# A change to a kernel

A Trainium2 kernel in raw Bass. Each change is traced through the code before it is run; then its result is given, and at the end why.

## The inputs

From the reference program:

~~~python
kernel_name = 'mk_gnn_ffn_d2_gnn_r8_6d3f58'
~~~

The reference program's inputs, by name, type and shape:

~~~text
x: float32 [1250, 512]
src: int32 [41250]
dst: int32 [41250]
edge_attr_512: float32 [41250, 512]
L0_gnn_Wm: float32 [512, 512]
L0_gnn_bm: float32 [512]
L0_gnn_Wu: float32 [512, 1024]
L0_gnn_bu: float32 [512]
L0_gnn_gamma: float32 [512]
L0_gnn_beta: float32 [512]
L0_ffn_router_w: float32 [8, 512]
L0_ffn_w1_all: float32 [8, 256, 512]
L0_ffn_b1_all: float32 [8, 256]
L0_ffn_w2_all: float32 [8, 512, 256]
L0_ffn_b2_all: float32 [8, 512]
L1_gnn_eps: float32 []
L1_gnn_W1: float32 [512, 1024]
L1_gnn_b1: float32 [1024]
L1_gnn_g1: float32 [1024]
L1_gnn_be1: float32 [1024]
L1_gnn_W2: float32 [1024, 512]
L1_gnn_b2: float32 [512]
L1_gnn_g2: float32 [512]
L1_gnn_be2: float32 [512]
L1_ffn_gfc1_w: float32 [512, 512]
L1_ffn_gfc1_b: float32 [512]
L1_ffn_gfc2_w: float32 [8, 512]
L1_ffn_gfc2_b: float32 [8]
L1_ffn_W1: float32 [256, 512]
L1_ffn_b1: float32 [256]
L1_ffn_W2: float32 [512, 256]
L1_ffn_b2: float32 [512]
L1_ffn_ln_g: float32 [512]
L1_ffn_ln_b: float32 [512]
L1_ffn_tv_W1: float32 [8, 256, 512]
L1_ffn_tv_b1: float32 [8, 256]
L1_ffn_tv_W2: float32 [8, 512, 256]
L1_ffn_tv_b2: float32 [8, 512]
L1_ffn_tv_ln_g: float32 [8, 512]
L1_ffn_tv_ln_b: float32 [8, 512]
~~~

## The kernel

This version passes the check below. Parts that the changes do not touch are left out, as marked.

~~~python
from contextlib import ExitStack
import concourse.bass as bass
from concourse import mybir
F32 = mybir.dt.float32
F32R = mybir.dt.float32r
F16 = mybir.dt.float16
BF16 = mybir.dt.bfloat16
I32 = mybir.dt.int32
U32 = mybir.dt.uint32
ALU = mybir.AluOpType
ACT = mybir.ActivationFunctionType
AX = mybir.AxisListType.X
P = 128
NODES, D, EDGES = 1250, 512, 41250
TILES, TP = 10, 125
KT = D // P
GROUP = 4
GROUPS = -(-EDGES // (GROUP * P))
CHUNKS = GROUPS * GROUP
EXPERTS, FF = 8, 256
HID = 1024
EPS = 1e-5
MERGE = 0.03
COLS = [(0, 417), (417, 417), (834, 416)]
NC3 = len(COLS)
BANKS = 8
VEC = {}
# ... lines 28 to 32 left out
NVEC = _at
# ... lines 34 to 61 left out
def norm_calls():
    calls = [("h0", t) for t in range(TILES)]
    for t in range(TILES):
        calls += [("update", t), ("x1", t)]
    calls += [("x2", t) for t in range(TILES)] + [("up", h) for h in range(8)] + [("down", h) for h in range(KT)]
    calls += [("x3", t) for t in range(TILES)] + [("y", t) for t in range(TILES)]
    return {call: n for n, call in enumerate(calls)}
def gnn_ffn_kernel(nc, a, out):
    job_number = psum_jobs()
    norm_number = norm_calls()
    with ExitStack() as ctx:
        def sb(name, shape, dt=F32):
            return ctx.enter_context(nc.sbuf_tensor(name, shape, dt))
        def sem(name):
            return ctx.enter_context(nc.semaphore(name))
        XR = sb("X", [P, TILES * D])
        H = sb("H", [TP, TILES, D])
        HT = sb("HT", [P, KT, NODES])
        AT = sb("AT", [P, TILES * NODES])
        U = sb("U", [P, 8 * NODES])
        W = sb("W", [P, 8192])
        rows = sb("rows", [TP, 3, D])
        hi = sb("hi", [P, GROUP, D], F32R)
        lo = sb("lo", [P, GROUP, D], F32R)
        dst_hot_r = sb("dst_hot_r", [P, GROUP, P], F32R)
        ident = sb("ident", [P, P])
        vec = sb("vec", [P, NVEC])
        small = sb("small", [P, 208])
        rng = sb("rng", [2, 16], I32)
        AT3 = AT[0:TP, :].rearrange("p (s n) -> p s n", s=TILES)
        def view(region, at, parts, *shape):
            n = 1
            for s in shape:
                n *= s
            v = region[0:parts, at:at + n]
            if len(shape) == 2:
                return v.rearrange("p (a b) -> p a b", a=shape[0])
            return v
        X = view(XR, 0, TP, TILES, D)
        ZT = view(U, 0, P, KT, NODES)
        UP = KT * NODES
        a_row = view(U, UP, TP, NODES)
        s_row = view(U, UP + 1250, TP, D)
        edge_rows = view(XR, 0, P, GROUP, D)
        src_hot = XR[:, 2048:4548].bitcast(BF16).rearrange("p (s n) -> p s n", s=GROUP)
        iota = U[:, UP + 3012:UP + 3637].bitcast(F16)
        dst_hot = U[:, UP + 1800:UP + 2056].bitcast(BF16).rearrange("p (s n) -> p s n", s=GROUP)
        dst_f = view(U, UP + 3766, P, CHUNKS)
        src_f = view(U, UP + 4090, P, CHUNKS)
        ge = U[:, UP + 4414:UP + 4738].bitcast(BF16).rearrange("p (s n) -> p s n", s=2)
        idx = U[:, 0:2 * CHUNKS].bitcast(I32)
        first_g = view(U, 700, TILES, CHUNKS)
        last_g = view(U, 1100, TILES, CHUNKS)
        hit = view(U, 1500, TILES, CHUNKS)
        sign = U[:, 1900:1900 + 11].bitcast(BF16)
        aggT = view(U, UP, P, KT, NODES)
        degB = view(W, 6144, P, NODES)
        recB = view(XR, 0, P, NODES)
        hidden = [view(U, s * 2 * NODES, P, 2, NODES) for s in range(2)]
        gateT = view(U, 0, EXPERTS, NODES)
        gate = view(U, UP + 2100, TP, TILES, EXPERTS)
        probs = view(U, UP + 2200, TP, TILES, EXPERTS)
        top_v = view(U, UP + 2300, TP, TILES, EXPERTS)
        top_i = U[0:TP, UP + 2400:UP + 2480].bitcast(U32).rearrange("p (t e) -> p t e", t=TILES)
        top_f = view(U, UP + 2500, TP, TILES, EXPERTS)
        pick = view(U, UP + 2600, TP, TILES, EXPERTS)
        pick2 = view(U, UP + 2700, TP, TILES, EXPERTS)
        iota8 = sb("iota8", [TP, EXPERTS])
        rtmp = view(U, UP + 2810, TP, TILES)
        rsum = view(U, UP + 2820, TP, TILES)
        rw = view(U, UP + 2840, TP, 2, TILES)
        moe_b2 = view(U, UP + 3200, EXPERTS, D)
        router_w = sb("router_w", [P, KT, EXPERTS])
        UT = view(U, 0, P, 8, NODES)
        eyeps = view(U, UP + 3900, TP, TP)
        w_msg = view(W, 0, P, KT, D)
        w_upd = view(W, 2048, P, 8, D)
# ... lines 139 to 156 left out
        psum = [ctx.enter_context(nc.psum_tensor(f"psum{b}", [P, 512], F32)) for b in range(BANKS)]
# ... lines 158 to 183 left out
        def Q(t):
            return job_number[t]
        idx_in, x_in, vec_in, wmsg_in, wupd_in, rows_in = (sem(n) for n in (
            "idx_in", "x_in", "vec_in", "wmsg_in", "wupd_in", "rows_in"))
# ... lines 188 to 196 left out
        rows_landed = [sem(f"edge_rows_landed{j}") for j in range(GROUP)]
        hi_ready = [sem(f"hi_ready{j}") for j in range(GROUP)]
        lo_ready = [sem(f"lo_ready{j}") for j in range(GROUP)]
        hot_ready = [sem(f"hot_ready{j}") for j in range(GROUP)]
        chunk_done = [sem(f"chunk_done{j}") for j in range(GROUP)]
        dst_ready = [sem(f"dst_ready{j}") for j in range(GROUP)]
        a_copied, s_copied, a_T, s_T, aT_copied, sT_copied = (
            [sem(f"{n}{p}") for p in range(2)] for n in ("a_copied", "s_copied", "a_T", "s_T", "aT_copied", "sT_copied"))
        bank_full = [sem(f"bank_full{b}") for b in range(BANKS)]
        bank_free = [sem(f"bank_free{b}") for b in range(BANKS)]
# ... lines 207 to 212 left out
        h1_ready, pair_b1_set = sem("h1_ready"), sem("pair_b1_set")
        logits_in, exp_done, gate_ready = sem("logits_in"), sem("exp_done"), sem("gate_ready")
        diag_done, xh_done, bias_done = sem("diag_done"), sem("xh_done"), sem("bias_done")
        h2_ready, h3_ready = sem("h2_ready"), sem("h3_ready")
        up_norm, up_done = sem("up_norm"), sem("up_done")
        down_norm, down_done = sem("down_norm"), sem("down_done")
        gsum_done, ghm_ready, g_ready = sem("gsum_done"), sem("ghm_ready"), sem("g_ready")
        w1m_ready, w2m_ready, out_ready, stored = (sem(n) for n in (
            "w1m_ready", "w2m_ready", "out_ready", "stored"))
        class Groups:
            def __init__(self, eng, one_tile):
                self.eng = eng
                self.done = eng.alloc_register("groups_done")
                self.first, self.end = eng.alloc_register("first"), eng.alloc_register("end")
                eng.wait_ge(rng_ready, 1)
                eng.reg_mov(self.done, 0)
                self.load(0)
                one_tile(self, 0, 0, 0)
                with eng.Fori(0, TILES // 2 - 1) as i:
                    one_tile(self, i * 2 + 1, 1, i)
                    one_tile(self, i * 2 + 2, 0, i + 1)
                one_tile(self, TILES - 1, 1, TILES // 2 - 1)
            def load(self, t):
                self.eng.reg_load(self.first, rng[0:1, bass.ds(t, 1)])
                self.eng.reg_load(self.end, rng[1:2, bass.ds(t, 1)])
            def walk(self, t, group, after_group0=None):
                eng = self.eng
                first = eng.snap(self.first, min_val=0, max_val=GROUPS - 3)
                end = eng.snap(self.end, min_val=3, max_val=GROUPS)
                def one(index, which):
                    group(index, eng.snap(self.done, min_val=0, max_val=GROUPS * TILES), which)
                    eng.reg_add(self.done, self.done, 1)
                one(first, 0)
                if after_group0:
                    after_group0()
                one(first + 1, 1)
                with eng.Fori(first + 2, end) as index:
                    one(index, None)
                if not isinstance(t, int) or t < TILES - 1:
                    self.load(t + 1)
        def full(eng, job, loops=0):
            n = Q(job)
            eng.wait_ge(bank_full[n % BANKS], loops + (n // BANKS + 1))
        def emptied(eng, job):
            n = Q(job)
            eng.wait_ge(bank_free[n % BANKS], n // BANKS + 1)
        def bank(job):
            return psum[Q(job) % BANKS]
        def frees(ins, job):
            ins.then_inc(bank_free[Q(job) % BANKS], 1)
        def tile(ap, t):
            return ap[:, :, t * TP:(t + 1) * TP]
        block = ctx.enter_context(nc.Block())
        @block.sync
        def _(sp):
            sp.dma_start(idx, a["edges"]).then_inc(idx_in, 16)
            for t in range(TILES):
                sp.dma_start(H[:, t, :], a["x"][t * TP:(t + 1) * TP, :]).then_inc(x_in, 16)
            sp.dma_start(vec[:, :], a["vec"]).then_inc(vec_in, 16)
            sp.dma_start(eps_in, a["eps"].broadcast_to([TP, 1])).then_inc(vec_in, 16)
            sp.dma_start(router_w[:, :, :], a["router_w"]).then_inc(landed["router_w"], 16)
            sp.dma_start(w_msg, a["w_msg"]).then_inc(wmsg_in, 16)
            sp.dma_start(w_upd, a["w_upd"]).then_inc(wupd_in, 16)
            for r in range(3):
                sp.dma_start(rows[:, r, :], a["rows"][r:r + 1, :].broadcast_to([TP, D])).then_inc(rows_in, 16)
            def load_tile(groups, t, p, u):
                def group(index, n, which):
                    for j in range(GROUP):
                        sp.wait_ge(hi_ready[j], n)
                        sp.wait_ge(lo_ready[j], n)
                        sp.dma_start(edge_rows[:, j, :],
                                     a["edge_attr"][bass.ds(index * (GROUP * P) + j * P, P), :])\
                          .then_inc(rows_landed[j], 16)
                groups.walk(t, group)
            Groups(sp, load_tile)
            sp.wait_ge(agg_ready, NC3 * KT)
            for t in range(TILES):
                sp.dma_start(X[:, t, :], a["x"][t * TP:(t + 1) * TP, :]).then_inc(x_in, 16)
            full(sp, ("update", TILES - 1))
            for s in range(2):
                sp.dma_start(moe_w1[s], a["moe_w1"][s]).then_inc(moe_in[s], 16)
                sp.dma_start(moe_w2[s], a["moe_w2"][s]).then_inc(moe_in[s], 16)
            sp.dma_start(w1, a["w1"]).then_inc(landed["w1"], 16)
            sp.dma_start(moe_b2, a["moe_b2"]).then_inc(landed["moe_b2"], 16)
            with sp.Fori(0, EXPERTS // 2 - 1) as pair:
                for s in range(2):
                    full(sp, ("moe_out", s, TILES - 1), loops=pair * 4)
                    sp.dma_start(moe_w1[s], a["moe_w1"][bass.ds(pair * 2 + (2 + s), 1), :, :, :].rearrange("e p k f -> p (e k) f"))\
                      .then_inc(moe_in[s], 16)
                    sp.dma_start(moe_w2[s], a["moe_w2"][bass.ds(pair * 2 + (2 + s), 1), :, :, :].rearrange("e p k f -> p (e k) f"))\
                      .then_inc(moe_in[s], 16)
            full(sp, ("moe_out", EXPERTS - 1, TILES - 1))
            sp.dma_start(w2, a["w2"]).then_inc(landed["w2"], 16)
            full(sp, ("gin", NC3 - 1, KT - 1))
            sp.dma_start(gfc1, a["gfc1"]).then_inc(landed["tv_w1"], 16)
            sp.dma_start(tv_w1, a["tv_w1"]).then_inc(landed["tv_w1"], 16)
            sp.dma_start(ffn_w1, a["ffn_w1"]).then_inc(landed["tv_w1"], 16)
            sp.dma_start(ffn_w2, a["ffn_w2"]).then_inc(landed["tv_w1"], 16)
            full(sp, ("down", KT - 1, NC3 - 1))
            sp.dma_start(tv_rows, a["tv_rows"]).then_inc(landed["ffn_small"], 16)
            sp.dma_start(gfc2, a["gfc2"]).then_inc(landed["ffn_small"], 16)
            sp.dma_start(gfc2_b, a["gfc2_b"]).then_inc(landed["ffn_small"], 16)
            sp.dma_start(tv_w2, a["tv_w2"]).then_inc(landed["tv_w2"], 16)
            for t in range(TILES):
                sp.wait_ge(out_ready, t + 1)
                sp.dma_start(out[t * TP:(t + 1) * TP, :], X[:, t, :]).then_inc(stored, 16)
            sp.wait_ge(stored, 16 * TILES)
        @block.gpsimd
        def _(pl):
            pl.memset(ident[:, :], 0.0).then_inc(pool, 1)
            pl.memset(minus_half, -0.5).then_inc(pool, 1)
            pl.wait_ge(pool, 2)
            pl.affine_select(out=ident[:, :], in_=ident[:, :], compare_op=ALU.not_equal, fill=1.0, base=0,
                             pattern=[[-1, P]], channel_multiplier=1).then_inc(consts, 1)
            pl.iota(iota[:, :], pattern=[[1, NODES]], base=0, channel_multiplier=0,
                    allow_small_or_imprecise_dtypes=True).then_inc(consts, 1)
            pl.iota(first_g, pattern=[[-1, GROUPS], [0, GROUP]], base=GROUPS, channel_multiplier=0,
                    allow_small_or_imprecise_dtypes=True).then_inc(consts, 1)
            pl.iota(last_g, pattern=[[1, GROUPS], [0, GROUP]], base=1, channel_multiplier=0,
                    allow_small_or_imprecise_dtypes=True).then_inc(consts, 1)
            pl.iota(iota8[:, :], pattern=[[1, EXPERTS]], base=0, channel_multiplier=0,
                    allow_small_or_imprecise_dtypes=True).then_inc(consts, 1)
            pl.wait_ge(vec_in, 32)
            pl.tensor_scalar(eps1, eps_in, 1.0, None, ALU.add).then_inc(pool, 1)
            def inv_std(name, i):
                pl.wait_ge(var_ready, norm_number[name, i] + 1)
                if name in ("up", "down"):
                    o, v = ch_rstd, ch_ve
                else:
                    o, v = ln_rs[:, i:i + 1], ln_ve[:, i:i + 1]
                pl.tensor_tensor(o, v, minus_half[0:v.shape[0], :], ALU.pow).then_inc(inv_std_ready, 1)
            for t in range(TILES):
                inv_std("h0", t)
            def rest_tile(groups, t, p, u):
                def group(index, n, which):
                    for j in range(0, GROUP, 2):
                        pl.wait_ge(chunk_done[j], n)
                        pl.wait_ge(hi_ready[j], n + 1)
                        pl.tensor_tensor(lo[:, j, :], edge_rows[:, j, :], hi[:, j, :].bitcast(F32),
                                         ALU.subtract).then_inc(lo_ready[j], 1)
                groups.walk(t, group)
            Groups(pl, rest_tile)
            for t in range(TILES):
                inv_std("update", t)
                inv_std("x1", t)
            full(pl, ("update", TILES - 1))
            pl.wait_ge(pool, 3)
            pl.tensor_scalar(eyeps, ident[0:TP, 0:TP], eps1, None, ALU.mult).then_inc(pool, 1)
            pl.wait_ge(pool, 4)
            for t in range(TILES):
                d = AT3[:, t, t * TP:(t + 1) * TP]
                pl.tensor_tensor(d, d, eyeps, ALU.add).then_inc(diag_done, 1)
            for t in range(TILES):
                inv_std("x2", t)
            for t in range(TILES):
                pl.wait_ge(h2_ready, t + 1)
                pl.tensor_tensor(X[:, t, :], X[:, t, :], H[:, t, :], ALU.add).then_inc(xh_done, 1)
            for name, n_out in (("up", 8), ("down", KT), ("x3", TILES)):
                for h in range(n_out):
                    inv_std(name, h)
            emptied(pl, ("rows", 0))
            emptied(pl, ("rows", 2))
            for t in range(TILES):
                pl.wait_ge(h3_ready, t + 1)
                emptied(pl, ("h3_T", t))
                pl.tensor_tensor(H[:, t, :], H[:, t, :], rows[:, 0, :], ALU.add).then_inc(bias_done, 1)
                pl.tensor_tensor(X[:, t, :], X[:, t, :], rows[:, 2, :], ALU.add).then_inc(bias_done, 1)
            for t in range(TILES):
                inv_std("y", t)
        @block.scalar
        def _(ac):
            ac.wait_ge(vec_in, 32)
            for t in range(TILES):
                ac.wait_ge(h0_T, t + 1)
                nc.scalar.activation(tile(HT, t), psum[4 + t % 4][:, 0:KT * TP].rearrange("p (k n) -> p k n", k=KT),
                                     ACT.Copy).then_inc(h0_copied, 1)
            def copy_counts(q, p, u, t):
                c, w = COLS[q]
                nc.scalar.activation(a_row[:, c:c + w], psum[4 * p + 1 + q][0:TP, 0:w], ACT.Copy,
                                     accum_out=degp[:, q, bass.ds(t, 1)]).then_inc(a_copied[p], 1)
            def copy_counts_T(q, p, u, t):
                s = min(4, TILES - 4 * q)
                nc.scalar.activation(AT3[:, 4 * q:4 * q + s, bass.ds(t * TP, TP)],
                                     psum[4 * p + 1 + q][0:TP, 0:s * TP].rearrange("p (s n) -> p s n", s=s),
                                     ACT.Copy).then_inc(aT_copied[p], 1)
            def split_tile(groups, t, p, u):
                before = not (isinstance(t, int) and t == 0)
                bp, bu = 1 - p, (u if p else u - 1)
                prev = t - 1
                def group(index, n, which):
                    for j in range(GROUP):
                        ac.wait_ge(rows_landed[j], (n + 1) * 16)
                        ac.wait_ge(chunk_done[j], n)
                        nc.scalar.activation(hi[:, j, :], edge_rows[:, j, :], ACT.Copy).then_inc(hi_ready[j], 1)
                        ac.wait_ge(hot_ready[j], n + 1)
                        nc.scalar.activation(dst_hot_r[:, j, 0:TP], dst_hot[:, j, 0:TP], ACT.Copy)\
                            .then_inc(dst_ready[j], 1)
                        if before and which == 0 and j < 3:
                            if j == 0:
                                ac.wait_ge(chunk_done[GROUP - 1], n)
                                ac.wait_ge(a_T[p], u)
                            copy_counts(j, bp, bu, prev)
                        if before and which == 1 and j < 3:
                            if j == 0:
                                ac.wait_ge(a_T[bp], bu + 1)
                            copy_counts_T(j, bp, bu, prev)
                groups.walk(t, group)
            groups = Groups(ac, split_tile)
            ac.wait_ge(chunk_done[GROUP - 1], ac.snap(groups.done, min_val=0, max_val=GROUPS * TILES))
            ac.wait_ge(a_T[0], TILES // 2)
            for q in range(3):
                copy_counts(q, 1, TILES // 2 - 1, TILES - 1)
            ac.wait_ge(a_T[1], TILES // 2)
            for q in range(3):
                copy_counts_T(q, 1, TILES // 2 - 1, TILES - 1)
            for q in range(3):
                w = min(4, TILES - 4 * q) * TP
                full(ac, ("deg", q))
                frees(nc.scalar.activation(degB[:, q * 500:q * 500 + w], bank(("deg", q))[:, 0:w], ACT.Copy), ("deg", q))
            for t in range(TILES + 2):
                if t < TILES:
                    emptied(ac, ("update", t))
                    nc.scalar.activation(act_out[t % 2], upd[t % 2], ACT.Gelu).then_inc(gelu_done, 1)
                if t >= 2:
                    job = ("h1_T", t - 2)
                    full(ac, job)
                    frees(nc.scalar.activation(tile(HT, t - 2), bank(job)[:, 0:KT * TP].rearrange("p (k n) -> p k n", k=KT),
                                               ACT.Copy), job)
            emptied(ac, ("router",))
            nc.scalar.activation(probs, probs, ACT.Exp).then_inc(exp_done, 1)
            with ac.Fori(0, EXPERTS // 2) as pair:
                n = Q(("moe_hidden", 1, 1, NC3 - 1))
                ac.wait_ge(bank_free[n % BANKS], pair * 4 + (n // BANKS - 3))
                nc.scalar.activation(pair_b1, vec[:, bass.ds(pair * 4 + VEC["moe_b1"][0], 4)], ACT.Copy)\
                    .then_inc(pair_b1_set, 1)
                ac.wait_ge(pair_b1_set, pair + 1)
# ... lines 449 to 506 left out
        def _(ve):
            steps = [0]
            def did(ins):
                steps[0] += 1
                ins.then_inc(dve, 1)
            def settle():
                ve.wait_ge(dve, steps[0])
            def chain(ins):
                did(ins)
                settle()
            def layer_norm_stats(src, t):
                chain(nc.vector.bn_stats(ln_st[:, t, :], src))
                chain(nc.vector.bn_aggr(ln_mv[:, t, :], ln_st[:, t, :]))
                nc.vector.tensor_scalar(ln_ve[:, t:t + 1], ln_mv[:, t, 1:2], EPS, None, ALU.add).then_inc(var_ready, 1)
            def normalize(dst, src, name, t):
                ve.wait_ge(inv_std_ready, norm_number[name, t] + 1)
                return nc.vector.tensor_scalar(dst, src, ln_mv[:, t, 0:1], ln_rs[:, t:t + 1], ALU.subtract, ALU.mult)
# ... lines 524 to 535 left out
            for i in range(TILES + 1):
                if i >= 2:
                    ve.wait_ge(hits_used, i - 1)
                nc.vector.tensor_scalar(ge[:, i % 2, :], dst_f, float(i * TP), None, ALU.is_ge).then_inc(hits, 1)
            ve.wait_ge(hits_used, TILES + 1)
            ve.wait_ge(consts, 5)
            for c, g in ((0, first_g), (1, last_g)):
                chain(nc.vector.scalar_tensor_tensor(out=hit, in0=psum[0][0:TILES, 0:CHUNKS], scalar=0.0, in1=g,
                                                     op0=ALU.is_gt, op1=ALU.mult))
                chain(nc.vector.tensor_reduce(last_first[:, c:c + 1], hit, AX, ALU.max))
            chain(nc.vector.tensor_scalar(lo_n[:, 0:1], last_first[:, 0:1], -1.0, float(GROUPS), ALU.mult, ALU.add))
            chain(nc.vector.tensor_scalar(lo_n[:, 0:1], lo_n[:, 0:1], float(GROUPS - 3), None, ALU.min))
            nc.vector.scalar_tensor_tensor(out=lo_n[:, 1:2], in0=lo_n[:, 0:1], scalar=3.0, in1=last_first[:, 1:2],
                                           op0=ALU.add, op1=ALU.max).then_inc(range_ready, 1)
            ve.wait_ge(range_T, 1)
            nc.vector.tensor_copy(rng[:, 0:TILES], psum[1][0:2, 0:TILES]).then_inc(rng_ready, 1)
            ve.wait_ge(x_in, 16 * TILES)
            for t in range(TILES + 1):
                if t < TILES:
                    layer_norm_stats(H[:, t, :], t)
                if t >= 1:
                    normalize(H[:, t - 1, :], H[:, t - 1, :], "h0", t - 1).then_inc(h0_ready, 1)
            def copy_sums(p, u):
                nc.vector.tensor_copy(s_row, psum[4 * p][0:TP, :]).then_inc(s_copied[p], 1)
            def copy_sums_T(p, t):
                nc.vector.tensor_copy(ZT[:, :, bass.ds(t * TP, TP)],
                                      psum[4 * p][:, 0:KT * TP].rearrange("p (k n) -> p k n", k=KT)).then_inc(sT_copied[p], 1)
            def hot_tile(groups, t, p, u):
                before = not (isinstance(t, int) and t == 0)
                bp, bu = 1 - p, (u if p else u - 1)
                prev = t - 1
                def group(index, n, which):
                    for j in range(GROUP):
                        ve.wait_ge(chunk_done[j], n)
                        at = index * GROUP + j
                        nc.vector.tensor_scalar(src_hot[:, j, :], iota[:, :], src_f[:, bass.ds(at, 1)], None, ALU.is_equal)
                        nc.vector.tensor_scalar(dst_hot[:, j, 0:TP], iota[:, bass.ds(t * TP, TP)],
                                                dst_f[:, bass.ds(at, 1)], None, ALU.is_equal).then_inc(hot_ready[j], 1)
                        if j % 2 == 1:
                            ve.wait_ge(hi_ready[j], n + 1)
                            nc.vector.tensor_tensor(lo[:, j, :], edge_rows[:, j, :], hi[:, j, :].bitcast(F32),
                                                    ALU.subtract).then_inc(lo_ready[j], 1)
                        if before and which == 0 and j == 0:
                            ve.wait_ge(chunk_done[GROUP - 1], n)
                            ve.wait_ge(s_T[p], u)
                            copy_sums(bp, bu)
                        if before and which == 1 and j == 1:
                            ve.wait_ge(s_T[bp], bu + 1)
                            copy_sums_T(bp, prev)
                groups.walk(t, group)
            groups = Groups(ve, hot_tile)
            ve.wait_ge(chunk_done[GROUP - 1], ve.snap(groups.done, min_val=0, max_val=GROUPS * TILES))
            ve.wait_ge(s_T[0], TILES // 2)
            copy_sums(1, TILES // 2 - 1)
            ve.wait_ge(s_T[1], TILES // 2)
            copy_sums_T(1, TILES - 1)
            for p in range(2):
                ve.wait_ge(a_copied[p], 3 * TILES // 2)
            chain(nc.vector.tensor_tensor(deg[:, :], degp[:, 0, :], degp[:, 1, :], ALU.add))
            chain(nc.vector.tensor_tensor(deg[:, :], deg[:, :], degp[:, 2, :], ALU.add))
            for p in range(2):
                ve.wait_ge(a_T[p], TILES // 2)
            nc.vector.tensor_tensor(deg_eye, ident[0:TP, 0:TP].unsqueeze(1).broadcast_to([TP, TILES, TP]),
                                    deg[:, :].unsqueeze(2).broadcast_to([TP, TILES, TP]), ALU.mult).then_inc(deg_diag, 1)
            for q, (c, w) in enumerate(COLS):
                for f in range(KT):
                    job = ("agg_in", q, f)
                    full(ve, job)
                    frees(nc.vector.tensor_tensor(ZT[:, f, c:c + w], bank(job)[:, 0:w], ZT[:, f, c:c + w], ALU.add), job)
            for q in range(3):
                emptied(ve, ("deg", q))
            chain(nc.vector.tensor_scalar(recB, degB, 1.0, None, ALU.max))
            chain(nc.vector.reciprocal(recB, recB))
            chain(nc.vector.tensor_tensor(degB, degB, recB, ALU.mult))
# ... lines 610 to 644 left out
            def per_node(v):
                return v.unsqueeze(2).broadcast_to([TP, TILES, EXPERTS])
# ... lines 647 to 688 left out
            for name, arr, n_out, normed, off, gv, bv in (("up", UT, 8, up_norm, 0, "g1", "be1"),
                                                          ("down", HT, KT, down_norm, 8, "g2", "be2")):
                for h in range(n_out):
# ... lines 692 to 695 left out
                    chain(nc.vector.bn_aggr(ch_mv, ch_stats))
                    nc.vector.tensor_scalar(ch_ve, ch_mv[:, 1:2], EPS, None, ALU.add).then_inc(var_ready, 1)
                    ve.wait_ge(inv_std_ready, norm_number[name, h] + 1)
                    sc, sh = bn_scale[:, off + h:off + h + 1], bn_shift[:, off + h:off + h + 1]
                    g0, b0 = VEC[gv][0] + h, VEC[bv][0] + h
                    chain(nc.vector.tensor_tensor(sc, ch_rstd, vec[:, g0:g0 + 1], ALU.mult))
                    chain(nc.vector.tensor_tensor(sh, ch_mv[:, 0:1], sc, ALU.mult))
                    nc.vector.tensor_tensor(sh, vec[:, b0:b0 + 1], sh, ALU.subtract).then_inc(normed, 1)
            for t in range(TILES + 1):
                if t < TILES:
# ... lines 706 to 752 left out
        def _(pe):
            def take(job, loops=0):
                n = Q(job)
                if n >= BANKS:
                    pe.wait_ge(bank_free[n % BANKS], loops + n // BANKS)
                return psum[n % BANKS]
            def fills(ins, job):
                ins.then_inc(bank_full[Q(job) % BANKS], 1)
            def product(job, out_ap, pairs, loops=0):
                take(job, loops)
                for i, (l, r) in enumerate(pairs):
                    mm = nc.tensor.matmul(out_ap, l, r, start=(i == 0), stop=(i == len(pairs) - 1))
                fills(mm, job)
# ... lines 766 to 770 left out
            pe.wait_ge(range_ready, 1)
            nc.tensor.transpose(psum[1][0:2, 0:TILES], lo_n, ident[0:TILES, 0:TILES]).then_inc(range_T, 1)
            for t in range(TILES):
                pe.wait_ge(h0_ready, t + 1)
                if t >= 4:
                    pe.wait_ge(h0_copied, t - 3)
                for f in range(KT):
                    mm = nc.tensor.transpose(psum[4 + t % 4][:, f * TP:(f + 1) * TP], H[:, t, f * P:(f + 1) * P],
                                             ident[0:TP, 0:TP])
                mm.then_inc(h0_T, 1)
            def turn(p, u):
                pe.wait_ge(a_copied[p], u * 3 + 3)
                for st in range(TILES):
                    mm = nc.tensor.transpose(psum[4 * p + 1 + st // 4][0:TP, (st % 4) * TP:(st % 4 + 1) * TP],
                                             a_row[:, st * TP:(st + 1) * TP], ident[0:TP, 0:TP])
                mm.then_inc(a_T[p], 1)
                pe.wait_ge(s_copied[p], u + 1)
                for f in range(KT):
                    mm = nc.tensor.transpose(psum[4 * p][:, f * TP:(f + 1) * TP], s_row[:, f * P:(f + 1) * P],
                                             ident[0:TP, 0:TP])
                mm.then_inc(s_T[p], 1)
            def sum_tile(groups, t, p, u):
                before = not (isinstance(t, int) and t == 0)
                pe.wait_ge(sT_copied[p], u)
                nc.tensor.matmul(psum[4 * p][0:TP, :], zeros[:, 0:TP], zeros[:, 0:D], start=True, stop=False,
                                 skip_group_check=True)
                pe.wait_ge(aT_copied[p], u * 3)
                for q, (c, w) in enumerate(COLS):
                    nc.tensor.matmul(psum[4 * p + 1 + q][0:TP, 0:w], zeros[:, 0:TP], zeros[:, 0:w], start=True, stop=False,
                                     skip_group_check=True)
                def group(index, n, which):
                    for j in range(GROUP):
                        pe.wait_ge(hot_ready[j], n + 1)
                        for q, (c, w) in enumerate(COLS):
                            nc.tensor.matmul(psum[4 * p + 1 + q][0:TP, 0:w], dst_hot[:, j, 0:TP], src_hot[:, j, c:c + w],
                                             start=False, stop=False, skip_group_check=True)
                        pe.wait_ge(dst_ready[j], n + 1)
                        nc.tensor.matmul(psum[4 * p][0:TP, :], dst_hot_r[:, j, 0:TP], hi[:, j, :], start=False, stop=False,
                                         skip_group_check=True)
                        pe.wait_ge(lo_ready[j], n + 1)
                        nc.tensor.matmul(psum[4 * p][0:TP, :], dst_hot_r[:, j, 0:TP], lo[:, j, :], start=False, stop=False,
                                         skip_group_check=True).then_inc(chunk_done[j], 1)
                groups.walk(t, group, (lambda: turn(1 - p, u if p else u - 1)) if before else None)
            pe.wait_ge(h0_copied, TILES)
            Groups(pe, sum_tile)
            turn(1, TILES // 2 - 1)
            for p in range(2):
                pe.wait_ge(aT_copied[p], 3 * TILES // 2)
                pe.wait_ge(sT_copied[p], TILES // 2)
            pe.wait_ge(deg_diag, 1)
            for q in range(3):
                job = ("deg", q)
                b = take(job)
                for i in range(min(4, TILES - 4 * q)):
                    mm = nc.tensor.matmul(b[:, i * TP:(i + 1) * TP], ones[0:TP, :], deg_eye[:, 4 * q + i, :], start=True, stop=True)
                fills(mm, job)
            for q, (c, w) in enumerate(COLS):
                for f in range(KT):
# ... lines 829 to 832 left out
            for q, (c, w) in enumerate(COLS):
                for o in range(KT):
# ... lines 835 to 838 left out
                    product(job, bank(job)[:, 0:w],
                            [(w_msg[:, k, o * P:(o + 1) * P], ZT[:, k, c:c + w]) for k in range(KT)])
            pe.wait_ge(wupd_in, 16)
            pe.wait_ge(agg_ready, NC3 * KT)
            def transposed(job, t):
                b = take(job)
                for f in range(KT):
                    mm = nc.tensor.transpose(b[:, f * TP:(f + 1) * TP], H[:, t, f * P:(f + 1) * P], ident[0:TP, 0:TP])
                fills(mm, job)
# ... lines 848 to 973 left out
def kernel(**inputs):
# ... lines 975 to 978 left out
    def kxm(w):
        return np.ascontiguousarray(w.reshape(-1, P, w.shape[1]).transpose(1, 0, 2))
    pad = GROUPS * GROUP * P - EDGES
    def chunked(i, fill):
        return np.concatenate([i, np.full(pad, fill, np.int32)]).reshape(CHUNKS, P).T
    def cols(v):
        return v.reshape(-1, P).T
# ... lines 986 to 1009 left out
    aps = {n: nc.dram_tensor(f"in_{n}", v.shape, mybir.dt.from_np(v.dtype), kind="ExternalInput").ap()
           for n, v in f.items()}
    out = nc.dram_tensor("out", (NODES, D), F32, kind="ExternalOutput").ap()
# ... lines 1013 to 1016 left out
~~~

## The check

Each version is built for the chip and then run in the instruction-level simulator with its race detector on. The run must end, and the outputs must be finite and agree with the reference within bounds. A version can fail by a data race, a semaphore race, a deadlock, NaN or inf, wrong values, a read of memory that it has not written, or a refusal by the build. The simulator fills memory that was never written with NaN and refuses most reads of bytes that still belong to an earlier tile. The race detector takes semaphore waits and drains, with what follows from them, as order. Queue order serves between TensorE's matmuls and transposes, except in the row-tile case below; on another engine it does not order a compute instruction's write after an earlier compute instruction's read, whatever the distance. It also counts as data races, when nothing orders them, two engines on one PSUM bank and 32-partition quadrant, reads included; two matmuls from different row tiles of one tiling mode into one bank and quadrant; and two Pool instructions in which different Q7 cores both read or both write the same 16 partitions, the cores being counted from each operand's start partition. A wait on an engine's compute instruction covers its earlier compute instructions. Most reads of SBUF or PSUM bytes last written under another tensor's name are refused, padding included.

## Change 1, to the kernel above

~~~diff
--- before.py
+++ after.py
@@ -102,10 +102,10 @@
         UP = KT * NODES
         a_row = view(U, UP, TP, NODES)
         s_row = view(U, UP + 1250, TP, D)
-        edge_rows = view(XR, 0, P, GROUP, D)
-        src_hot = XR[:, 2048:4548].bitcast(BF16).rearrange("p (s n) -> p s n", s=GROUP)
+        edge_rows = view(XR, 0, P, 2 * GROUP, D)
+        src_hot = W[:, 3072:8072].bitcast(BF16).rearrange("p (s n) -> p s n", s=2 * GROUP)
         iota = U[:, UP + 3012:UP + 3637].bitcast(F16)
-        dst_hot = U[:, UP + 1800:UP + 2056].bitcast(BF16).rearrange("p (s n) -> p s n", s=GROUP)
+        dst_hot = XR[:, 4096:4608].bitcast(BF16).rearrange("p (s n) -> p s n", s=2 * GROUP)
         dst_f = view(U, UP + 3766, P, CHUNKS)
         src_f = view(U, UP + 4090, P, CHUNKS)
         ge = U[:, UP + 4414:UP + 4738].bitcast(BF16).rearrange("p (s n) -> p s n", s=2)
@@ -219,19 +219,23 @@
         gsum_done, ghm_ready, g_ready = sem("gsum_done"), sem("ghm_ready"), sem("g_ready")
         w1m_ready, w2m_ready, out_ready, stored = (sem(n) for n in (
             "w1m_ready", "w2m_ready", "out_ready", "stored"))
+        def slots(eng, n, *rings):
+            half = eng.snap((n % 2) * GROUP, min_val=0, max_val=GROUP)
+            return [[ring[:, bass.ds(half + j, 1), :].rearrange("p a d -> p (a d)") for j in range(GROUP)]
+                    for ring in rings]
         class Groups:
             def __init__(self, eng, one_tile):
                 self.eng = eng
                 self.done = eng.alloc_register("groups_done")
                 self.first, self.end = eng.alloc_register("first"), eng.alloc_register("end")
                 eng.wait_ge(rng_ready, 1)
-                eng.reg_mov(self.done, 0)
+                eng.reg_mov(self.done, 1)
                 self.load(0)
-                one_tile(self, 0, 0, 0)
-                with eng.Fori(0, TILES // 2 - 1) as i:
-                    one_tile(self, i * 2 + 1, 1, i)
-                    one_tile(self, i * 2 + 2, 0, i + 1)
-                one_tile(self, TILES - 1, 1, TILES // 2 - 1)
+                one_tile(self, 0, 0, 1)
+                with eng.Fori(1, TILES // 2) as i:
+                    one_tile(self, i * 2 - 1, 1, i)
+                    one_tile(self, i * 2, 0, i + 1)
+                one_tile(self, TILES - 1, 1, TILES // 2)
             def load(self, t):
                 self.eng.reg_load(self.first, rng[0:1, bass.ds(t, 1)])
                 self.eng.reg_load(self.end, rng[1:2, bass.ds(t, 1)])
@@ -240,7 +244,7 @@
                 first = eng.snap(self.first, min_val=0, max_val=GROUPS - 3)
                 end = eng.snap(self.end, min_val=3, max_val=GROUPS)
                 def one(index, which):
-                    group(index, eng.snap(self.done, min_val=0, max_val=GROUPS * TILES), which)
+                    group(index, eng.snap(self.done, min_val=1, max_val=GROUPS * TILES), which)
                     eng.reg_add(self.done, self.done, 1)
                 one(first, 0)
                 if after_group0:
@@ -272,19 +276,22 @@
             sp.dma_start(eps_in, a["eps"].broadcast_to([TP, 1])).then_inc(vec_in, 16)
             sp.dma_start(router_w[:, :, :], a["router_w"]).then_inc(landed["router_w"], 16)
             sp.dma_start(w_msg, a["w_msg"]).then_inc(wmsg_in, 16)
-            sp.dma_start(w_upd, a["w_upd"]).then_inc(wupd_in, 16)
             for r in range(3):
                 sp.dma_start(rows[:, r, :], a["rows"][r:r + 1, :].broadcast_to([TP, D])).then_inc(rows_in, 16)
             def load_tile(groups, t, p, u):
                 def group(index, n, which):
+                    rows_in_slot, = slots(sp, n, edge_rows)
                     for j in range(GROUP):
                         sp.wait_ge(hi_ready[j], n)
                         sp.wait_ge(lo_ready[j], n)
-                        sp.dma_start(edge_rows[:, j, :],
+                        sp.dma_start(rows_in_slot[j],
                                      a["edge_attr"][bass.ds(index * (GROUP * P) + j * P, P), :])\
                           .then_inc(rows_landed[j], 16)
                 groups.walk(t, group)
             Groups(sp, load_tile)
+            for p in range(2):
+                sp.wait_ge(s_T[p], TILES // 2 + 1)
+            sp.dma_start(w_upd, a["w_upd"]).then_inc(wupd_in, 16)
             sp.wait_ge(agg_ready, NC3 * KT)
             for t in range(TILES):
                 sp.dma_start(X[:, t, :], a["x"][t * TP:(t + 1) * TP, :]).then_inc(x_in, 16)
@@ -345,12 +352,15 @@
                 inv_std("h0", t)
             def rest_tile(groups, t, p, u):
                 def group(index, n, which):
+                    rows_in_slot, = slots(pl, n, edge_rows)
                     for j in range(0, GROUP, 2):
-                        pl.wait_ge(chunk_done[j], n)
+                        pl.wait_ge(chunk_done[j], n + 1)
                         pl.wait_ge(hi_ready[j], n + 1)
-                        pl.tensor_tensor(lo[:, j, :], edge_rows[:, j, :], hi[:, j, :].bitcast(F32),
+                        pl.tensor_tensor(lo[:, j, :], rows_in_slot[j], hi[:, j, :].bitcast(F32),
                                          ALU.subtract).then_inc(lo_ready[j], 1)
                 groups.walk(t, group)
+            for j in range(0, GROUP, 2):
+                pl.sem_inc(lo_ready[j], 2)
             Groups(pl, rest_tile)
             for t in range(TILES):
                 inv_std("update", t)
@@ -400,31 +410,46 @@
                 bp, bu = 1 - p, (u if p else u - 1)
                 prev = t - 1
                 def group(index, n, which):
-                    for j in range(GROUP):
-                        ac.wait_ge(rows_landed[j], (n + 1) * 16)
-                        ac.wait_ge(chunk_done[j], n)
-                        nc.scalar.activation(hi[:, j, :], edge_rows[:, j, :], ACT.Copy).then_inc(hi_ready[j], 1)
+                    rows_in_slot, hot = slots(ac, n, edge_rows, dst_hot)
+                    def first_part(j):
+                        ac.wait_ge(rows_landed[j], n * 16)
+                        ac.wait_ge(chunk_done[j], n + 1)
+                        nc.scalar.activation(hi[:, j, :], rows_in_slot[j], ACT.Copy).then_inc(hi_ready[j], 1)
+                    def target(j):
                         ac.wait_ge(hot_ready[j], n + 1)
-                        nc.scalar.activation(dst_hot_r[:, j, 0:TP], dst_hot[:, j, 0:TP], ACT.Copy)\
-                            .then_inc(dst_ready[j], 1)
-                        if before and which == 0 and j < 3:
+                        nc.scalar.activation(dst_hot_r[:, j, 0:TP], hot[j][:, 0:TP], ACT.Copy).then_inc(dst_ready[j], 1)
+                    def move_previous(j):
+                        if before and which == 0:
                             if j == 0:
-                                ac.wait_ge(chunk_done[GROUP - 1], n)
+                                ac.wait_ge(chunk_done[GROUP - 1], n + 1)
                                 ac.wait_ge(a_T[p], u)
                             copy_counts(j, bp, bu, prev)
-                        if before and which == 1 and j < 3:
+                        if before and which == 1:
                             if j == 0:
                                 ac.wait_ge(a_T[bp], bu + 1)
                             copy_counts_T(j, bp, bu, prev)
+                    first_part(0)
+                    for j in range(GROUP):
+                        if j < GROUP - 1:
+                            first_part(j + 1)
+                        target(j)
+                        if j < 3:
+                            move_previous(j)
                 groups.walk(t, group)
+            for j in range(GROUP):
+                ac.sem_inc(hi_ready[j], 1)
+                ac.sem_inc(dst_ready[j], 1)
+            for p in range(2):
+                ac.sem_inc(a_copied[p], 3)
+                ac.sem_inc(aT_copied[p], 3)
             groups = Groups(ac, split_tile)
-            ac.wait_ge(chunk_done[GROUP - 1], ac.snap(groups.done, min_val=0, max_val=GROUPS * TILES))
-            ac.wait_ge(a_T[0], TILES // 2)
+            ac.wait_ge(chunk_done[GROUP - 1], ac.snap(groups.done, min_val=1, max_val=GROUPS * TILES) + 1)
+            ac.wait_ge(a_T[0], TILES // 2 + 1)
             for q in range(3):
-                copy_counts(q, 1, TILES // 2 - 1, TILES - 1)
-            ac.wait_ge(a_T[1], TILES // 2)
+                copy_counts(q, 1, TILES // 2, TILES - 1)
+            ac.wait_ge(a_T[1], TILES // 2 + 1)
             for q in range(3):
-                copy_counts_T(q, 1, TILES // 2 - 1, TILES - 1)
+                copy_counts_T(q, 1, TILES // 2, TILES - 1)
             for q in range(3):
                 w = min(4, TILES - 4 * q) * TP
                 full(ac, ("deg", q))
@@ -565,36 +590,50 @@
                 bp, bu = 1 - p, (u if p else u - 1)
                 prev = t - 1
                 def group(index, n, which):
-                    for j in range(GROUP):
+                    rows_in_slot, hot, hot_src = slots(ve, n, edge_rows, dst_hot, src_hot)
+                    def one_hots(j):
                         ve.wait_ge(chunk_done[j], n)
                         at = index * GROUP + j
-                        nc.vector.tensor_scalar(src_hot[:, j, :], iota[:, :], src_f[:, bass.ds(at, 1)], None, ALU.is_equal)
-                        nc.vector.tensor_scalar(dst_hot[:, j, 0:TP], iota[:, bass.ds(t * TP, TP)],
+                        nc.vector.tensor_scalar(hot_src[j], iota[:, :], src_f[:, bass.ds(at, 1)], None, ALU.is_equal)
+                        nc.vector.tensor_scalar(hot[j][:, 0:TP], iota[:, bass.ds(t * TP, TP)],
                                                 dst_f[:, bass.ds(at, 1)], None, ALU.is_equal).then_inc(hot_ready[j], 1)
-                        if j % 2 == 1:
-                            ve.wait_ge(hi_ready[j], n + 1)
-                            nc.vector.tensor_tensor(lo[:, j, :], edge_rows[:, j, :], hi[:, j, :].bitcast(F32),
-                                                    ALU.subtract).then_inc(lo_ready[j], 1)
-                        if before and which == 0 and j == 0:
-                            ve.wait_ge(chunk_done[GROUP - 1], n)
-                            ve.wait_ge(s_T[p], u)
-                            copy_sums(bp, bu)
-                        if before and which == 1 and j == 1:
-                            ve.wait_ge(s_T[bp], bu + 1)
-                            copy_sums_T(bp, prev)
+                    def rest_part(j):
+                        ve.wait_ge(chunk_done[j], n + 1)
+                        ve.wait_ge(hi_ready[j], n + 1)
+                        nc.vector.tensor_tensor(lo[:, j, :], rows_in_slot[j], hi[:, j, :].bitcast(F32),
+                                                ALU.subtract).then_inc(lo_ready[j], 1)
+                    for j in range(3):
+                        one_hots(j)
+                    rest_part(1)
+                    if before and which == 0:
+                        ve.wait_ge(chunk_done[GROUP - 1], n + 1)
+                        ve.wait_ge(s_T[p], u)
+                        copy_sums(bp, bu)
+                    if before and which == 1:
+                        ve.wait_ge(s_T[bp], bu + 1)
+                        copy_sums_T(bp, prev)
+                    one_hots(3)
+                    rest_part(3)
                 groups.walk(t, group)
+            for j in range(GROUP):
+                ve.sem_inc(hot_ready[j], 1)
+            for j in range(1, GROUP, 2):
+                ve.sem_inc(lo_ready[j], 2)
+            for p in range(2):
+                ve.sem_inc(s_copied[p], 1)
+                ve.sem_inc(sT_copied[p], 1)
             groups = Groups(ve, hot_tile)
-            ve.wait_ge(chunk_done[GROUP - 1], ve.snap(groups.done, min_val=0, max_val=GROUPS * TILES))
-            ve.wait_ge(s_T[0], TILES // 2)
-            copy_sums(1, TILES // 2 - 1)
-            ve.wait_ge(s_T[1], TILES // 2)
+            ve.wait_ge(chunk_done[GROUP - 1], ve.snap(groups.done, min_val=1, max_val=GROUPS * TILES) + 1)
+            ve.wait_ge(s_T[0], TILES // 2 + 1)
+            copy_sums(1, TILES // 2)
+            ve.wait_ge(s_T[1], TILES // 2 + 1)
             copy_sums_T(1, TILES - 1)
             for p in range(2):
-                ve.wait_ge(a_copied[p], 3 * TILES // 2)
+                ve.wait_ge(a_copied[p], 3 * (TILES // 2 + 1))
             chain(nc.vector.tensor_tensor(deg[:, :], degp[:, 0, :], degp[:, 1, :], ALU.add))
             chain(nc.vector.tensor_tensor(deg[:, :], deg[:, :], degp[:, 2, :], ALU.add))
             for p in range(2):
-                ve.wait_ge(a_T[p], TILES // 2)
+                ve.wait_ge(a_T[p], TILES // 2 + 1)
             nc.vector.tensor_tensor(deg_eye, ident[0:TP, 0:TP].unsqueeze(1).broadcast_to([TP, TILES, TP]),
                                     deg[:, :].unsqueeze(2).broadcast_to([TP, TILES, TP]), ALU.mult).then_inc(deg_diag, 1)
             for q, (c, w) in enumerate(COLS):
@@ -799,24 +838,30 @@
                     nc.tensor.matmul(psum[4 * p + 1 + q][0:TP, 0:w], zeros[:, 0:TP], zeros[:, 0:w], start=True, stop=False,
                                      skip_group_check=True)
                 def group(index, n, which):
+                    hot, hot_src = slots(pe, n, dst_hot, src_hot)
                     for j in range(GROUP):
                         pe.wait_ge(hot_ready[j], n + 1)
                         for q, (c, w) in enumerate(COLS):
-                            nc.tensor.matmul(psum[4 * p + 1 + q][0:TP, 0:w], dst_hot[:, j, 0:TP], src_hot[:, j, c:c + w],
+                            nc.tensor.matmul(psum[4 * p + 1 + q][0:TP, 0:w], hot[j][:, 0:TP], hot_src[j][:, c:c + w],
                                              start=False, stop=False, skip_group_check=True)
                         pe.wait_ge(dst_ready[j], n + 1)
                         nc.tensor.matmul(psum[4 * p][0:TP, :], dst_hot_r[:, j, 0:TP], hi[:, j, :], start=False, stop=False,
                                          skip_group_check=True)
-                        pe.wait_ge(lo_ready[j], n + 1)
+                        pe.wait_ge(lo_ready[j], n + 2)
                         nc.tensor.matmul(psum[4 * p][0:TP, :], dst_hot_r[:, j, 0:TP], lo[:, j, :], start=False, stop=False,
                                          skip_group_check=True).then_inc(chunk_done[j], 1)
                 groups.walk(t, group, (lambda: turn(1 - p, u if p else u - 1)) if before else None)
             pe.wait_ge(h0_copied, TILES)
+            for j in range(GROUP):
+                pe.sem_inc(chunk_done[j], 2)
+            for p in range(2):
+                pe.sem_inc(a_T[p], 1)
+                pe.sem_inc(s_T[p], 1)
             Groups(pe, sum_tile)
-            turn(1, TILES // 2 - 1)
+            turn(1, TILES // 2)
             for p in range(2):
-                pe.wait_ge(aT_copied[p], 3 * TILES // 2)
-                pe.wait_ge(sT_copied[p], TILES // 2)
+                pe.wait_ge(aT_copied[p], 3 * (TILES // 2 + 1))
+                pe.wait_ge(sT_copied[p], TILES // 2 + 1)
             pe.wait_ge(deg_diag, 1)
             for q in range(3):
                 job = ("deg", q)
~~~

### Trace

1. Inventory of the diff, in order.
- Views: `edge_rows` grows to 8 slots, XR 0:4096. `src_hot` moves to W 3072:8072 with 8 slots. `dst_hot` moves to XR 4096:4608 with 8 slots.
- `slots` is a new helper: register offset `(n % 2) * GROUP`, slot `half + j`.
- `Groups`: `done` starts at 1, u starts at 1, and the loop is `Fori(1, TILES // 2)`.
- SP: ring slot for the load; `w_upd` load moved behind `s_T[p] >= 6`.
- Pool: waits `chunk_done[j]` n+1; presets even `lo_ready` by 2.
- Scalar: `first_part` runs one chunk ahead; `rows_landed` n*16; presets `hi_ready` and `dst_ready` 1, `a_copied` and `aT_copied` 3; tail constants.
- Vector: one-hots for j 0 to 2, `rest_part(1)`, moves, one-hot 3, `rest_part(3)`; presets `hot_ready` 1, odd `lo_ready` 2, `s_copied` and `sT_copied` 1; tail constants.
- PE: ring operands, `lo_ready` n+2; presets `chunk_done` 2, `a_T` and `s_T` 1; tail constants.

2. Shapes and bytes. `edge_rows` is 8*512 = 4096 words. `dst_hot` is 512 words = 1024 bf16 = 8*128, ending at 4608 of 5120. `src_hot` is 5000 words = 10000 bf16 = 8*1250, ending at 8072 of 8192. `half` is 0 or 4, so `half + j` is at most 7. No allocation grows. A slot of `src_hot` is 2500 bytes, so its start keeps 2-byte alignment. The rearrange gives `[P, 512]`, `[P, 128]` or `[P, 1250]`, which the consumers slice as before. Operands stay in SBUF and keep their dtypes.

3. Who else holds those bytes? `w_msg` is W 0:2048, clear of 3072. `w_upd` is W 2048:6144 and overlaps `src_hot`; `degB` at 6144:7394 overlaps too. `recB` is XR 0:1250 and X reloads all of XR. Lines 139 to 156 and 158 to 183 are left out, and `zeros`, `ones` and `deg_eye` are placed there; the printed lines do not show them in W, so nothing is concluded about them.

4. Tile walk. Tile 0 has p=0, u=1. i=1 gives tiles 1 (p=1, u=1) and 2 (p=0, u=2). i=4 gives tiles 7 (u=4) and 8 (u=5). The last is tile 9 with p=1, u=5. All ten occur once. `load(t + 1)` reads at most column 9, and `prev` for i=1 is 0.

5. Does each preset match? `chunk_done[j]` is 2 before group 1 and n+2 after group n. `hi_ready`, `hot_ready` and `dst_ready` are n+1 after group n. `lo_ready` is n+2. PE waits `hot_ready` n+1, `dst_ready` n+1, `lo_ready` n+2: each names group n exactly. Could a preset land twice or from two engines? Even `lo_ready` comes only from Pool, odd only from Vector, the same engine that adds later, and the preset precedes its group work.

6. Row ring. SP for group n waits `hi_ready[j] >= n`, that is hi of n-1, and `lo_ready[j] >= n`, that is lo of n-2. Group 1 passes on presets. Group 2 needs `hi_ready` 2, group 1's split, and lo 2, the preset; it fills the other slot. Group 3 needs lo 3, so group 1's slot is fully read, since lo itself waited for hi. Can two loads share `rows_landed[j]` in flight? The load of n follows hi of n-1, which waited `(n-1) * 16`, so the older DMA has landed in full. The partial-count trap that the Trainium skill describes under "Why a DMA increments its semaphore by 16 and not by 1" is therefore absent.

7. One-hot ring. Vector at group n waits `chunk_done[j] >= n`, the end of group n-2, the last user of slot n%2. The scalar copy from `dst_hot` of n-2 precedes that chunk, because PE waited `dst_ready`. Group 1 and 2 both pass at 2. That order holds.

8. Single buffers. `hi` and `lo` for n are written after `chunk_done[j] >= n+1`, the end of n-1; that end also covers the lo subtraction reading `hi`, through PE's `lo_ready` wait. `dst_hot_r[j]` is written in `target(j)`, whose `first_part(j)` earlier on the scalar queue already waited the same value.

9. Hand-over. Tile 1, group 0: `chunk_done[3] >= n+1` is the last chunk of tile 0. `a_T[1] >= 1` and `s_T[1] >= 1` are presets. PE then does `turn(0, 1)`: `a_copied[0] >= 6` is 3+3; `s_copied[0] >= 2` is 1+1. Afterwards `a_T[0]` and `s_T[0]` are 2, and group 1 waits `bu + 1` = 2. Tile 2 (u=2) starts on `sT_copied[0] >= 2` and `aT_copied[0] >= 6`, which are tile 0's moves; its copies need `a_T[0] >= 2`, so `a_row` is free. Tile 9 does `turn(0, 5)` at 18 and 6. The tail `turn(1, 5)` waits 18 and 6: five copies plus preset give 18 and 6. Banks of the old parity are written only after these waits, so no PE/reader overlap appears.

10. Does the new order cycle? Vector's `rest_part(1)` needs hi[1] of n, made by the scalar before `target(0)`, with no need of a one-hot of n. `rest_part(3)` needs hi[3], which follows `target(0)`, `target(1)`: Vector has already issued one-hots 0 to 2. Scalar `target(3)` needs one-hot 3, which precedes `rest_part(3)`. Group 0: scalar `move_previous(0)` waits the previous group's chunk 3, whose inputs are all issued. Group 1: `a_T` and `s_T` need PE's turn after group 0; its inputs, including `copy_sums`, belong to group 0. Pool's even lo needs chunk n-1 and hi n. SP's next load needs only hi n-1 and lo n-2. Every wait points at earlier work.

11. First trip. PE presets after `h0_copied >= 10`. The scalar's h0 copies come before its groups and Vector's h0 normalisations before its own, so nothing waits on the preset backwards. The iotas were awaited by Vector through `consts` 5.

12. Tails. With G groups `done` is G+1 and `chunk_done` G+2, matching `+ 1`. `a_T` and `s_T` finish at 1+5 = 6; `3 * (TILES // 2 + 1)` is 18. The `w_upd` DMA waits both `s_T` at 6; the final `s_T[1]` transpose follows every `src_hot` matmul on PE, and Vector's writes precede those through `hot_ready`. PE still waits `wupd_in` before use, and the load does not depend on `agg_ready`, so no cycle forms. `degB` is written after `full(("deg", q))`, later still on PE. `recB` comes after that through `emptied`, and X reloads after `agg_ready`; Pool's and Vector's last reads of `edge_rows` are covered through PE's `lo_ready` waits.

13. Weighing. No printed line leaves a race, a count mismatch or a cycle. The riskiest new access is the `w_upd` DMA over the bytes of `src_hot`, closed by `sp.wait_ge(s_T[p], TILES // 2 + 1)`. Left open are the hidden views of lines 139 to 156 and how the builder lowers `n % 2`. The forecast is a pass.

Verdict before the run: it passes the check (chance of passing: 81 in 100).

### Result

The version passed the check.

## Why change 1 passed

A near version failed with a semaphore race:

~~~text
SemaphoreRace: Activation (I-1865) waits for semaphore $119 edge_rows_landed0 >= 32, which can be met by SP (I-102) (incremented it to 32) and also by SP (I-177) (incremented it to 48): on hardware the wait may pass after either.
~~~

From that version to this one (the hunks that bear on the fault; 9 others are left out):

~~~diff
--- before.py
+++ after.py
@@ -270,6 +271,4 @@
         def _(sp):
             sp.dma_start(idx, a["edges"]).then_inc(idx_in, 16)
-            for j in range(GROUP):
-                sp.sem_inc(rows_landed[j], 16)
             for t in range(TILES):
                 sp.dma_start(H[:, t, :], a["x"][t * TP:(t + 1) * TP, :]).then_inc(x_in, 16)
@@ -413,24 +411,32 @@
                 prev = t - 1
                 def group(index, n, which):
-                    slots = rows_slots(ac, n)
-                    for j in range(GROUP):
-                        ac.wait_ge(rows_landed[j], (n + 1) * 16)
-                        ac.wait_ge(chunk_done[j], n)
-                        nc.scalar.activation(hi[:, j, :], slots[j], ACT.Copy).then_inc(hi_ready[j], 1)
+                    rows_in_slot, hot = slots(ac, n, edge_rows, dst_hot)
+                    def first_part(j):
+                        ac.wait_ge(rows_landed[j], n * 16)
+                        ac.wait_ge(chunk_done[j], n + 1)
+                        nc.scalar.activation(hi[:, j, :], rows_in_slot[j], ACT.Copy).then_inc(hi_ready[j], 1)
+                    def target(j):
                         ac.wait_ge(hot_ready[j], n + 1)
-                        nc.scalar.activation(dst_hot_r[:, j, 0:TP], dst_hot[:, j, 0:TP], ACT.Copy)\
-                            .then_inc(dst_ready[j], 1)
-                        if before and which == 0 and j < 3:
+                        nc.scalar.activation(dst_hot_r[:, j, 0:TP], hot[j][:, 0:TP], ACT.Copy).then_inc(dst_ready[j], 1)
+                    def move_previous(j):
+                        if before and which == 0:
                             if j == 0:
-                                ac.wait_ge(chunk_done[GROUP - 1], n)
+                                ac.wait_ge(chunk_done[GROUP - 1], n + 1)
                                 ac.wait_ge(a_T[p], u)
                             copy_counts(j, bp, bu, prev)
-                        if before and which == 1 and j < 3:
+                        if before and which == 1:
                             if j == 0:
                                 ac.wait_ge(a_T[bp], bu + 1)
                             copy_counts_T(j, bp, bu, prev)
+                    first_part(0)
+                    for j in range(GROUP):
+                        if j < GROUP - 1:
+                            first_part(j + 1)
+                        target(j)
+                        if j < 3:
+                            move_previous(j)
                 groups.walk(t, group)
             for j in range(GROUP):
-                ac.sem_inc(hi_ready[j], 2)
+                ac.sem_inc(hi_ready[j], 1)
                 ac.sem_inc(dst_ready[j], 1)
             for p in range(2):
~~~

The weakest place is `rows_landed[j]`, one semaphore shared by the loads of both slots. SP issues load n after `sp.wait_ge(hi_ready[j], n)`. With `ac.sem_inc(hi_ready[j], 1)`, load 2 needs a value of 2, which only group 1's split gives. That split waited `ac.wait_ge(rows_landed[j], n * 16)`, 16 for group 1, so load 1 has landed in full before load 2 starts. Only one load per j is in flight.

The near version preset `hi_ready[j]` to 2 and `rows_landed[j]` to 16. SP's same wait then let loads 1 and 2 both pass with no split done; `lo_ready` did not hold them either, being n for group 2 against a preset of 2. The scalar wait `(n + 1) * 16` was 32 for group 1, while load 1 raised the count to 32 and load 2 to 48: the message's I-102 and I-177. The removed `rows_landed` preset only shifts the numbers; the `hi_ready` preset decides.

The message says that the wait may pass after either load. The Trainium skill's page on DMA gives the mechanism: with two DMAs in flight on one semaphore, partial increments of the second can meet a wait for the first. On a chip the near version could therefore split stale rows (not run).

The trace in hindsight. The forecast was right. Step 6 decided it: "the load of n follows hi of n-1, which waited `(n-1) * 16`", exactly what the near version lacked.

Recounted: `chunk_done` ends at 2+G, which is `done` (G+1) plus 1; `a_copied` at 3+15 = 18; `s_T` at 1+5 = 6.

Step 13 ranked the `w_upd` load over `src_hot` as riskiest; that order is sound too, but the shared load semaphore was where the near version broke. Step 3 left the views in lines 139 to 156 open, and step 13 the lowering of `n % 2`; the pass settles both for the build and the simulator only.

To carry over. When a ring of DMA slots shares one completion semaphore per stream, check that the presets on the issuer's waits still hold back load n+1 until load n has landed in full, as a consumer's wait for it shows. A preset one higher puts two loads in flight on that semaphore.
